# A change to a kernel

A Trainium2 kernel in Tile for eight cores. Each change is traced through the code before it is run; then its result is given, and at the end why.

## The inputs

From the reference program:

~~~python
kernel_name = 'mk_prb_d1_jaxref_r8_554655'
~~~

The reference program's inputs, by name, type and shape, before any split over the cores:

~~~text
L0_attn_hidden_states: bfloat16 [4, 512, 256]
L0_attn_Wi: bfloat16 [256, 256]
L0_attn_Wf: bfloat16 [256, 256]
L0_attn_Wg: bfloat16 [256, 256]
L0_attn_Wo: bfloat16 [256, 256]
L0_attn_gnorm_w: bfloat16 [256]
L0_ffn_w_router: bfloat16 [256, 128]
L0_ffn_w_gate: bfloat16 [256, 1024]
L0_ffn_w_up: bfloat16 [256, 1024]
L0_ffn_w_down: bfloat16 [128, 256]
L0_ffn_amplitudes: bfloat16 [128, 8, 2]
L0_ffn_expert_scale: bfloat16 [128]
L0_ffn_shared_w_gate: bfloat16 [256, 256]
L0_ffn_shared_w_up: bfloat16 [256, 256]
L0_ffn_shared_w_down: bfloat16 [256, 256]
~~~

## The kernel

This version passes the check below.

~~~python
from concourse import mybir, bass
from concourse.masks import make_identity
from concourse.replica_groups import logical_to_physical_core_id, get_dma_mask_from_physical, CoreAddress
F32 = mybir.dt.float32
BF = mybir.dt.bfloat16
ACT = mybir.ActivationFunctionType
OP = mybir.AluOpType
ET = mybir.EngineType
MARK = -float(2 ** 100)
def input_shard_spec():
    return {"L0_attn_hidden_states": (("core_a", "core_b"), "hbm", None)}
def route(arm, frm, to):
    base = arm.logical - arm.logical % 8
    src = logical_to_physical_core_id(base + frm, arm.node_id_4)
    dst = logical_to_physical_core_id(base + to, arm.node_id_4)
    a = CoreAddress.from_physical(dst)
    return a.pnc, a.rid, get_dma_mask_from_physical(src, dst)
def kernel(tc, ins, outs):
    nc = tc.nc
    x_d = ins["L0_attn_hidden_states"]
    out = outs[0]
    H, E, K, I = 256, 128, 8, 128
    V, A, P, G = nc.vector, nc.scalar, nc.tensor, nc.gpsimd
    with (
        tc.sbuf_pool(name="sb", bufs=1) as sb,
        tc.psum_pool(name="pm", bufs=8) as pm,
        tc.manual_schedule(engines={ET.PE, ET.DVE, ET.Activation, ET.Pool, ET.SP}),
    ):
        def T(name, shape, dt=BF):
            return sb.tile(shape, dt, name=name)
        def PS(shape, dt=F32):
            return pm.tile(shape, dt, name="mm")
        carry = T("carry", [128, 2])
        every = [T(f"every{j}", [128, 8, H]) for j in range(2)]
        x = T("x", [128, 2, H])
        wr = T("wr", [128, 2, E])
        wf = T("wf", [128, 2, H])
        wi = T("wi", [128, 2, H])
        wg = T("wg", [128, 2, H])
        wo = T("wo", [128, 2, H])
        gn = T("gn", [128, 2])
        amp = T("amp", [128, K, 2])
        esc = T("esc", [128, 1])
        wgate = T("wgate", [128, 2, K * I])
        wup = T("wup", [128, 2, K * I])
        wdn = T("wdn", [128, H])
        sg = T("sg", [128, 2, 2 * I])
        su = T("su", [128, 2, 2 * I])
        sd = T("sd", [128, 2, H])
        def kp(ap):
            return ap.rearrange("(c p) n -> p c n", p=128)
        for j in range(2):
            nc.sync.dma_start(out=x[:, j, :], in_=x_d[0, j * 128:(j + 1) * 128, :])
        nc.sync.dma_start(out=wr[:], in_=kp(ins["L0_ffn_w_router"][:, :]))
        nc.sync.dma_start(out=wf[:], in_=kp(ins["L0_attn_Wf"][:, :]))
        nc.sync.dma_start(out=wi[:], in_=kp(ins["L0_attn_Wi"][:, :]))
        nc.sync.dma_start(out=wg[:], in_=kp(ins["L0_attn_Wg"][:, :]))
        nc.sync.dma_start(out=wo[:], in_=kp(ins["L0_attn_Wo"][:, :]))
        for n in range(2):
            s = slice(n * 512, (n + 1) * 512)
            nc.sync.dma_start(out=wgate[:, :, s], in_=kp(ins["L0_ffn_w_gate"][:, s]))
            nc.sync.dma_start(out=wup[:, :, s], in_=kp(ins["L0_ffn_w_up"][:, s]))
            if n == 0:
                nc.sync.dma_start(out=esc[:], in_=ins["L0_ffn_expert_scale"][:].rearrange("(p o) -> p o", o=1))
        nc.sync.dma_start(out=sg[:], in_=kp(ins["L0_ffn_shared_w_gate"][:, :]))
        nc.sync.dma_start(out=su[:], in_=kp(ins["L0_ffn_shared_w_up"][:, :]))
        nc.sync.dma_start(out=sd[:], in_=kp(ins["L0_ffn_shared_w_down"][:, :]))
        nc.sync.dma_start(out=wdn[:], in_=ins["L0_ffn_w_down"][:, :])
        ident = T("ident", [128, 128])
        ones = T("ones", [128, 128])
        mhalf = T("mhalf", [128, 2], F32)
        warm = T("warm", [128, 1], F32)
        zc = T("zc", [128, 2, E + 4], F32)
        o = T("o", [128, 2, 256])
        V.memset(ones[:], 1.0)
        V.memset(warm[:], 0.0)
        V.memset(mhalf[:], -0.5)
        V.memset(zc[:, :, E:], 3.0e38)
        V.memset(o[:, :, 255:256], 0.0)
        make_identity(nc, ident[:])
        A.activation(out=warm[:], in_=warm[:], func=ACT.Exp)
        wps = PS([128, 128])
        def dummy(n):
            for _ in range(n):
                P.matmul(wps[:], lhsT=ones[:], rhs=ones[:], start=True, stop=True)
        dummy(18)
        with tc.collective(
            replica_groups=[list(range(8))],
            shared_outs=[carry[:], every[0][:, 1:8, :], every[1][:, 1:8, :]],
            sems=7,
        ) as cc:
            G.dma_start(out=gn[:], in_=ins["L0_attn_gnorm_w"][:].rearrange("(c p) -> p c", p=128))
            G.dma_start(out=amp[:], in_=ins["L0_ffn_amplitudes"][:, :, :])
            pid = V.partition_id()
            par = pid % 2
            st = T("st", [128, 2, 6], F32)
            mv = T("mv", [128, 2, 2], F32)
            vare = T("vare", [128, 2], F32)
            rstd = T("rstd", [128, 2], F32)
            negm = T("negm", [128, 2], F32)
            xn = T("xn", [128, 2, H])
            xT = T("xT", [128, 2, 256])
            xnT = T("xnT", [128, 2, 256])
            sbc = T("sbc", [128, E], F32)
            rep = T("rep", [128, 2, E + 4], F32)
            top = T("top", [128, 2, 8], F32)
            nb = T("nb", [128, 2], F32)
            zs = T("zs", [128, 2], F32)
            ws = T("ws", [128, 2], F32)
            ex = T("ex", [128, 2, E], F32)
            wsel = T("wsel", [128, 2, E])
            den = T("den", [128, 2], F32)
            rden = T("rden", [128, 2], F32)
            V.bn_stats(out=st[:, 0, :], in_=x[:, 0, :])
            V.bn_aggr(out=mv[:, 0, :], in_=st[:, 0, :])
            V.bn_stats(out=st[:, 1, :], in_=x[:, 1, :])
            V.tensor_scalar(out=vare[:, 0:1], in0=mv[:, 0, 1:2], scalar1=1e-5, scalar2=None, op0=OP.add)
            V.bn_aggr(out=mv[:, 1, :], in_=st[:, 1, :])
            V.tensor_scalar(out=negm[:, 0:1], in0=mv[:, 0, 0:1], scalar1=-1.0, scalar2=None, op0=OP.mult)
            V.tensor_scalar(out=vare[:, 1:2], in0=mv[:, 1, 1:2], scalar1=1e-5, scalar2=None, op0=OP.add)
            V.tensor_scalar(out=negm[:, 1:2], in0=mv[:, 1, 0:1], scalar1=-1.0, scalar2=None, op0=OP.mult)
            for j in range(2):
                G.tensor_tensor(out=rstd[:, j:j + 1], in0=vare[:, j:j + 1], in1=mhalf[:, 0:1], op=OP.pow)
            gnf = T("gnf", [128, 2], F32)
            G.tensor_scalar(out=gnf[:], in0=gn[:], scalar1=-0.25, scalar2=1.0, op0=OP.mult, op1=OP.mult)
            def wtrans(w, nm):
                wT = T(nm, [128, 2, H])
                p = PS([128, 2, H], BF)
                for c in range(2):
                    for r in range(2):
                        P.transpose(p[:, c, r * 128:(r + 1) * 128], w[:, r, c * 128:(c + 1) * 128], ident[:])
                return wT, p
            def xn_tile(j):
                p = PS([128, 2, 128], BF)
                V.tensor_scalar(out=xn[:, j, :], in0=x[:, j, :], scalar1=negm[:, j:j + 1], scalar2=rstd[:, j:j + 1], op0=OP.add, op1=OP.mult)
                for c in range(2):
                    P.transpose(p[:, c, :], xn[:, j, c * 128:(c + 1) * 128], ident[:])
                return p
            xtp = [PS([128, 2, 128], BF) for _ in range(2)]
            for j in range(2):
                for c in range(2):
                    P.transpose(xtp[j][:, c, :], x[:, j, c * 128:(c + 1) * 128], ident[:])
                A.copy(out=xT[:, :, j * 128:(j + 1) * 128], in_=xtp[j][:])
            dummy(2)
            sp = PS([128, E])
            for c in range(2):
                P.matmul(sp[:], lhsT=ones[:], rhs=wr[:, c, :], start=c == 0, stop=c == 1)
            A.copy(out=sbc[:], in_=sp[:])
            zp = PS([128, 2, E])
            for j in range(2):
                for c in range(2):
                    P.matmul(zp[:, j, :], lhsT=xT[:, c, j * 128:(j + 1) * 128], rhs=wr[:, c, :], start=c == 0, stop=c == 1)
            wfT, wfp = wtrans(wf, "wfT")
            A.copy(out=wfT[:], in_=wfp[:])
            xnp0 = xn_tile(0)
            V.scalar_tensor_tensor(out=zc[:, 0, 0:E], in0=sbc[:], scalar=negm[:, 0:1], in1=zp[:, 0, :], op0=OP.mult, op1=OP.add)
            wiT, wip = wtrans(wi, "wiT")
            A.copy(out=wiT[:], in_=wip[:])
            xnp1 = xn_tile(1)
            V.tensor_copy(out=xnT[:, :, 0:128], in_=xnp0[:])
            V.scalar_tensor_tensor(out=zc[:, 1, 0:E], in0=sbc[:], scalar=negm[:, 1:2], in1=zp[:, 1, :], op0=OP.mult, op1=OP.add)
            V.tensor_copy(out=xnT[:, :, 128:256], in_=xnp1[:])
            wgT, wgp = wtrans(wg, "wgT")
            A.copy(out=wgT[:], in_=wgp[:])
            woT, wop = wtrans(wo, "woT")
            for j in range(2):
                V.max(out=top[:, j, :], in_=zc[:, j, :])
            V.match_replace(out=rep[:, 0, :], in_to_replace=top[:, 0, :], in_values=zc[:, 0, :], imm_value=MARK)
            V.scalar_tensor_tensor(out=nb[:], in0=top[:, :, 4], scalar=-1.0, in1=rstd[:], op0=OP.mult, op1=OP.mult)
            V.match_replace(out=rep[:, 1, :], in_to_replace=top[:, 1, :], in_values=zc[:, 1, :], imm_value=MARK)
            for c in range(2):
                V.tensor_scalar(out=woT[:, c, :], in0=wop[:, c, :], scalar1=gnf[:, c:c + 1], scalar2=None, op0=OP.mult)
            tt = [T(f"tt{m}", [128, 2, 256], F32) for m in range(2)]
            gt = T("gt", [128, 2, 256], F32)
            si = T("si", [128, 2, 256], F32)
            nv = T("nv", [128, 2, 256], F32)
            o2 = T("o2", [128, 2, 256])
            ut = T("ut", [128, 2, 256])
            sgg = T("sgg", [128, 2, 256])
            def proj_half(p, q, wT, m):
                for c in range(2):
                    P.matmul(p[:, q, :], lhsT=wT[:, c, m * 128:(m + 1) * 128], rhs=xnT[:, c, :], start=c == 0, stop=c == 1)
            fi = [PS([128, 2, 256]) for _ in range(2)]
            for m in range(2):
                proj_half(fi[m], 0, wfT, m)
                proj_half(fi[m], 1, wiT, m)
            sq = T("sq", [128, K, 2], F32)
            pp = T("pp", [128, K], F32)
            ps4 = T("ps4", [128, 4], F32)
            ps2 = T("ps2", [128, 2], F32)
            ps1 = T("ps1", [128, 1], F32)
            pr = T("pr", [128, 1], F32)
            mixf = T("mixf", [128, K], F32)
            mix = T("mix", [128, K])
            G.tensor_tensor(out=sq[:], in0=amp[:], in1=amp[:], op=OP.mult)
            G.tensor_tensor(out=pp[:], in0=sq[:, :, 0], in1=sq[:, :, 1], op=OP.add)
            G.tensor_tensor(out=ps4[:], in0=pp[:, 0:4], in1=pp[:, 4:8], op=OP.add)
            G.tensor_tensor(out=ps2[:], in0=ps4[:, 0:2], in1=ps4[:, 2:4], op=OP.add)
            G.tensor_tensor(out=ps1[:], in0=ps2[:, 0:1], in1=ps2[:, 1:2], op=OP.add)
            G.tensor_scalar(out=ps1[:], in0=ps1[:], scalar1=1e-8, scalar2=1.0, op0=OP.add, op1=OP.mult)
            def gates(m):
                A.activation(out=tt[m][:], in_=fi[m][:], func=ACT.Tanh, scale=0.5)
                G.tensor_scalar(out=gt[:, m, :], in0=tt[m][:, 0, :], scalar1=0.5, scalar2=0.5, op0=OP.mult, op1=OP.add)
                V.scalar_tensor_tensor(out=si[:, m, :], in0=tt[m][:, 1, :], scalar=1.0, in1=fi[m][:, 1, :], op0=OP.add, op1=OP.mult)
                V.scalar_tensor_tensor(out=nv[:, m, :], in0=tt[m][:, 0, :], scalar=1.0, in1=si[:, m, :], op0=OP.subtract, op1=OP.mult)
            gates(0)
            gates(1)
            V.reciprocal(out=pr[:], in_=ps1[:])
            G.tensor_tensor(out=mixf[:], in0=pp[:], in1=esc[:].to_broadcast([128, K]), op=OP.mult)
            G.tensor_scalar(out=mix[:], in0=mixf[:], scalar1=pr[:, 0:1], scalar2=1.0, op0=OP.mult, op1=OP.mult)
            for j in range(2):
                A.activation(out=ex[:, j, :], in_=zc[:, j, 0:E], func=ACT.Exp, scale=rstd[:, j:j + 1], bias=nb[:, j:j + 1], accum_out=zs[:, j:j + 1])
            A.activation(out=warm[:], in_=warm[:], func=ACT.Silu)
            with tc.If(par == 0):
                for m in range(2):
                    V.tensor_tensor_scan(out=o[:, m, :], data0=gt[:, m, :], data1=nv[:, m, :], initial=0.0, op0=OP.mult, op1=OP.add)
            for j in range(2):
                V.scalar_tensor_tensor(out=wsel[:, j, :], in0=rep[:, j, 0:E], scalar=MARK, in1=ex[:, j, :], op0=OP.is_equal, op1=OP.mult, accum_out=ws[:, j:j + 1])
            V.scalar_tensor_tensor(out=den[:], in0=zs[:], scalar=1e-8, in1=ws[:], op0=OP.mult, op1=OP.add)
            V.reciprocal(out=rden[:], in_=den[:])
            for arm in tc.SwitchCoreId([ET.Pool], n=128):
                r = arm.logical % 8
                if r % 2 == 0:
                    pnc, rid, mask = route(arm, r, r + 1)
                    for m in range(2):
                        cc.remote_dma(carry[:, m:m + 1], o[:, m, 255:256], remote_sem=cc.sems[m], pid=pnc, routing_id=rid, dma_engine_mask=mask)
                else:
                    for m in range(2):
                        cc.wait_inc(cc.sems[m], bin(route(arm, r - 1, r)[2]).count("1"), acquire=[carry[:, m:m + 1]])
            def gate_up(j, n):
                tj = slice(j * 128, (j + 1) * 128)
                s = slice(n * 512, (n + 1) * 512)
                g, u = PS([128, 512]), PS([128, 512])
                for c in range(2):
                    P.matmul(g[:], lhsT=xnT[:, c, tj], rhs=wgate[:, c, s], start=c == 0, stop=c == 1)
                for c in range(2):
                    P.matmul(u[:], lhsT=xnT[:, c, tj], rhs=wup[:, c, s], start=c == 0, stop=c == 1)
                return g, u
            def mm_gu(p, w, j, n):
                for c in range(2):
                    P.matmul(p[:], lhsT=xnT[:, c, j * 128:(j + 1) * 128], rhs=w[:, c, n * 512:(n + 1) * 512], start=c == 0, stop=c == 1)
            def act(nm, g):
                sgt = T("sgt" + nm, [128, 512])
                A.activation(out=sgt[:], in_=g[:], func=ACT.Silu)
                return sgt
            def mul(nm, sgt, u):
                bas = T("bas" + nm, [128, 4, 128])
                V.tensor_tensor(out=bas[:].rearrange("p a b -> p (a b)"), in0=sgt[:], in1=u[:], op=OP.mult)
                return bas
            def mul_c(nm, sgt, u, j):
                bas = T("bas" + nm, [128, 4, 128])
                for k in range(4):
                    V.scalar_tensor_tensor(out=bas[:, k, :], in0=u[:, k * 128:(k + 1) * 128], scalar=cj[:, j, 4 + k:5 + k],
                                           in1=sgt[:, k * 128:(k + 1) * 128], op0=OP.mult, op1=OP.mult)
                return bas
            g00, u00 = gate_up(0, 0)
            g01, u01 = gate_up(0, 1)
            hg = PS([128, 2, 256])
            for m in range(2):
                proj_half(hg, m, sg, m)
            wtp = PS([128, 2, 128], BF)
            for j in range(2):
                P.transpose(wtp[:, j, :], wsel[:, j, :], ident[:])
            wselT = T("wselT", [128, 2, 128])
            A.copy(out=wselT[:], in_=wtp[:])
            hu = PS([128, 2, 256])
            for m in range(2):
                proj_half(hu, m, su, m)
            cp = PS([128, 2, K])
            for j in range(2):
                P.matmul(cp[:, j, :], lhsT=wselT[:, j, :], rhs=mix[:], start=True, stop=True)
            cj = T("cj", [128, 2, K], F32)
            V.tensor_tensor(out=cj[:], in0=cp[:], in1=rden[:].unsqueeze(2).to_broadcast([128, 2, K]), op=OP.mult)
            sgt00 = act("00", g00)
            sgt01 = act("01", g01)
            shg = T("shg", [128, 2, 256])
            hT = T("hT", [128, 2, 256])
            A.activation(out=shg[:], in_=hg[:], func=ACT.Silu)
            bas00 = mul("00", sgt00, u00)
            with tc.If(par == 1):
                init = T("init", [128, 2], F32)
                V.tensor_copy(out=init[:], in_=carry[:])
                for m in range(2):
                    V.tensor_tensor_scan(out=o[:, m, :], data0=gt[:, m, :], data1=nv[:, m, :], initial=init[:, m:m + 1], op0=OP.mult, op1=OP.add)
            bas01 = mul("01", sgt01, u01)
            gp = PS([128, 2, 256])
            for m in range(2):
                proj_half(gp, m, wgT, m)
            A.activation(out=sgg[:], in_=gp[:], func=ACT.Silu)
            g10, u10 = gate_up(1, 0)
            sgt10 = act("10", g10)
            diag = {}
            for j, n in ((0, 0), (0, 1), (1, 0), (1, 1)):
                diag[j, n] = T(f"diag{j}{n}", [128, 4, 128])
                G.tensor_tensor(out=diag[j, n][:], in0=ident[:].unsqueeze(1).to_broadcast([128, 4, 128]),
                                in1=cj[:, j, n * 4:n * 4 + 4].unsqueeze(2).to_broadcast([128, 4, 128]), op=OP.mult)
            g11, u11 = gate_up(1, 1)
            sgt11 = act("11", g11)
            tjs = [slice(j * 128, (j + 1) * 128) for j in range(2)]
            rs = T("rs", [128, 2], F32)
            rse = T("rse", [128, 2], F32)
            mT = T("mT", [128, 2, 128])
            fs, fins = [], []
            ub = T("ub", [128, 512])
            A.copy(out=ub[:], in_=u11[:])
            for c in range(2):
                A.activation(out=o2[:, c, :], in_=o[:, c, :], func=ACT.Square)
            for j in range(2):
                V.tensor_tensor(out=ut[:, :, tjs[j]], in0=o[:, :, tjs[j]], in1=sgg[:, :, tjs[j]], op=OP.mult)
            V.tensor_tensor(out=hT[:], in0=shg[:], in1=hu[:], op=OP.mult)
            def combo(mp, j, n, b):
                for k in range(4):
                    P.matmul(mp[:], lhsT=b[:, k, :], rhs=diag[j, n][:, k, :], start=(n == 0 and k == 0), stop=(n == 1 and k == 3))
            def down_pre(j):
                f = PS([128, H])
                P.matmul(f[:], lhsT=ident[:], rhs=x[:, j, :], start=True, stop=False)
                for c in range(2):
                    P.matmul(f[:], lhsT=hT[:, c, tjs[j]], rhs=sd[:, c, :], start=False, stop=False)
                fs.append(f)
            down_pre(0)
            down_pre(1)
            mp0 = PS([128, 128])
            combo(mp0, 0, 0, bas00)
            combo(mp0, 0, 1, bas01)
            A.copy(out=mT[:, 0, :], in_=mp0[:])
            fx = T("fx", [128, 2, H], F32)
            rp = PS([128, 2])
            for j in range(2):
                for c in range(2):
                    P.matmul(rp[:, j:j + 1], lhsT=o2[:, c, tjs[j]], rhs=ones[:, 0:1], start=c == 0, stop=c == 1)
            V.tensor_scalar(out=rse[:], in0=rp[:], scalar1=0.0625 / H, scalar2=1e-5, op0=OP.mult, op1=OP.add)
            G.tensor_tensor(out=rs[:], in0=rse[:], in1=mhalf[:], op=OP.pow)
            aps = []
            for j in range(2):
                ap = PS([128, H])
                for c in range(2):
                    P.matmul(ap[:], lhsT=ut[:, c, tjs[j]], rhs=woT[:, c, :], start=c == 0, stop=c == 1)
                aps.append(ap)
            P.matmul(fs[0][:], lhsT=mT[:, 0, :], rhs=wdn[:], start=False, stop=True)
            A.copy(out=fx[:, 0, :], in_=fs[0][:])
            A.activation(out=fx[:, 1, :], in_=aps[1][:], func=ACT.Copy, scale=rs[:, 1:2])
            bas10 = mul("10", sgt10, u10)
            bas11 = mul("11", sgt11, ub)
            mp1 = PS([128, 128])
            combo(mp1, 1, 0, bas10)
            combo(mp1, 1, 1, bas11)
            A.copy(out=mT[:, 1, :], in_=mp1[:])
            P.matmul(fs[1][:], lhsT=mT[:, 1, :], rhs=wdn[:], start=False, stop=True)
            fins += [every[j][:, 0, :] for j in range(2)]
            V.scalar_tensor_tensor(out=fins[0], in0=aps[0][:], scalar=rs[:, 0:1], in1=fx[:, 0, :], op0=OP.mult, op1=OP.add)
            V.tensor_tensor(out=fins[1], in0=fx[:, 1, :], in1=fs[1][:], op=OP.add)
            def tot(arm, ranks):
                return sum(bin(route(arm, q, 0)[2]).count("1") for q in ranks)
            pieces = ((0, (0, 1)), (0, (2, 3, 4, 5)), (0, (6, 7)), (1, (0, 1, 2, 3)), (1, (4, 5, 6, 7)))
            for arm in tc.SwitchCoreId([ET.Pool], n=128):
                r = arm.logical % 8
                if r:
                    for j in range(2):
                        g = [p[0] == j and r in p[1] for p in pieces].index(True)
                        pnc, rid, mask = route(arm, r, 0)
                        cc.remote_dma(every[j][:, r, :], fins[j], remote_sem=cc.sems[2 + g], pid=pnc, routing_id=rid, dma_engine_mask=mask)
                else:
                    for g, (j, q) in enumerate(pieces):
                        lo = max(q[0], 1)
                        cc.wait_inc(cc.sems[2 + g], tot(arm, [p for p in q if p]), acquire=[every[j][:, lo:q[-1] + 1, :]])
        o_v = out[:, :, :].flatten().rearrange("(r j p h) -> j p r h", j=2, p=128, h=H)
        spid = nc.sync.partition_id()
        with tc.If(spid == 0):
            for j, q in pieces:
                s = slice(q[0], q[-1] + 1)
                nc.sync.dma_start(out=o_v[j, :, s, :], in_=every[j][:, s, :])
~~~

## The check

Each version is built for the chip and then run in the instruction-level simulator with its race detector on. The run must end, and the outputs must be finite and agree with the reference within bounds. A version can fail by a data race, a semaphore race, a deadlock, NaN or inf, wrong values, a read of memory that it has not written, or a refusal by the build. The simulator fills memory that was never written with NaN and refuses most reads of bytes that still belong to an earlier tile. Tile gives a tile its slot at its first write; tiles of one tag take their slots in the order in which the code first writes them, while other ready work may be reordered; a deadlock over slots is found when the kernel is built.

## Change 1, to the kernel above

~~~diff
--- before.py
+++ after.py
@@ -215,7 +215,7 @@
                 for m in range(2):
                     V.tensor_tensor_scan(out=o[:, m, :], data0=gt[:, m, :], data1=nv[:, m, :], initial=0.0, op0=OP.mult, op1=OP.add)
             for j in range(2):
-                V.scalar_tensor_tensor(out=wsel[:, j, :], in0=rep[:, j, 0:E], scalar=MARK, in1=ex[:, j, :], op0=OP.is_equal, op1=OP.mult, accum_out=ws[:, j:j + 1])
+                G.scalar_tensor_tensor(out=wsel[:, j, :], in0=rep[:, j, 0:E], scalar=MARK, in1=ex[:, j, :], op0=OP.is_equal, op1=OP.mult, accum_out=ws[:, j:j + 1])
             V.scalar_tensor_tensor(out=den[:], in0=zs[:], scalar=1e-8, in1=ws[:], op0=OP.mult, op1=OP.add)
             V.reciprocal(out=rden[:], in_=den[:])
             for arm in tc.SwitchCoreId([ET.Pool], n=128):
@@ -255,98 +255,99 @@
                 return bas
             g00, u00 = gate_up(0, 0)
             g01, u01 = gate_up(0, 1)
-            hg = PS([128, 2, 256])
+            gp = PS([128, 2, 256])
             for m in range(2):
-                proj_half(hg, m, sg, m)
+                proj_half(gp, m, wgT, m)
             wtp = PS([128, 2, 128], BF)
             for j in range(2):
                 P.transpose(wtp[:, j, :], wsel[:, j, :], ident[:])
             wselT = T("wselT", [128, 2, 128])
             A.copy(out=wselT[:], in_=wtp[:])
-            hu = PS([128, 2, 256])
-            for m in range(2):
-                proj_half(hu, m, su, m)
+            g10 = PS([128, 512])
+            mm_gu(g10, wgate, 1, 0)
             cp = PS([128, 2, K])
             for j in range(2):
                 P.matmul(cp[:, j, :], lhsT=wselT[:, j, :], rhs=mix[:], start=True, stop=True)
             cj = T("cj", [128, 2, K], F32)
             V.tensor_tensor(out=cj[:], in0=cp[:], in1=rden[:].unsqueeze(2).to_broadcast([128, 2, K]), op=OP.mult)
+            diag = {}
+            for j, n in ((0, 0), (0, 1), (1, 0), (1, 1)):
+                diag[j, n] = T(f"diag{j}{n}", [128, 4, 128])
+                G.tensor_tensor(out=diag[j, n][:], in0=ident[:].unsqueeze(1).to_broadcast([128, 4, 128]),
+                                in1=cj[:, j, n * 4:n * 4 + 4].unsqueeze(2).to_broadcast([128, 4, 128]), op=OP.mult)
             sgt00 = act("00", g00)
             sgt01 = act("01", g01)
-            shg = T("shg", [128, 2, 256])
-            hT = T("hT", [128, 2, 256])
-            A.activation(out=shg[:], in_=hg[:], func=ACT.Silu)
+            u10 = PS([128, 512])
+            mm_gu(u10, wup, 1, 0)
             bas00 = mul("00", sgt00, u00)
+            g11, u11 = gate_up(1, 1)
+            A.activation(out=sgg[:], in_=gp[:], func=ACT.Silu)
+            sgt10 = act("10", g10)
+            ub0 = T("ub0", [128, 512])
+            A.copy(out=ub0[:], in_=u10[:])
+            sgt11 = act("11", g11)
             with tc.If(par == 1):
                 init = T("init", [128, 2], F32)
                 V.tensor_copy(out=init[:], in_=carry[:])
                 for m in range(2):
                     V.tensor_tensor_scan(out=o[:, m, :], data0=gt[:, m, :], data1=nv[:, m, :], initial=init[:, m:m + 1], op0=OP.mult, op1=OP.add)
             bas01 = mul("01", sgt01, u01)
-            gp = PS([128, 2, 256])
+            for c in range(2):
+                A.activation(out=o2[:, c, :], in_=o[:, c, :], func=ACT.Square)
+            ub1 = T("ub1", [128, 512])
+            A.copy(out=ub1[:], in_=u11[:])
+            hg, hu = PS([128, 2, 256]), PS([128, 2, 256])
             for m in range(2):
-                proj_half(gp, m, wgT, m)
-            A.activation(out=sgg[:], in_=gp[:], func=ACT.Silu)
-            g10, u10 = gate_up(1, 0)
-            sgt10 = act("10", g10)
-            diag = {}
-            for j, n in ((0, 0), (0, 1), (1, 0), (1, 1)):
-                diag[j, n] = T(f"diag{j}{n}", [128, 4, 128])
-                G.tensor_tensor(out=diag[j, n][:], in0=ident[:].unsqueeze(1).to_broadcast([128, 4, 128]),
-                                in1=cj[:, j, n * 4:n * 4 + 4].unsqueeze(2).to_broadcast([128, 4, 128]), op=OP.mult)
-            g11, u11 = gate_up(1, 1)
-            sgt11 = act("11", g11)
+                proj_half(hg, m, sg, m)
+            for m in range(2):
+                proj_half(hu, m, su, m)
             tjs = [slice(j * 128, (j + 1) * 128) for j in range(2)]
             rs = T("rs", [128, 2], F32)
             rse = T("rse", [128, 2], F32)
             mT = T("mT", [128, 2, 128])
-            fs, fins = [], []
-            ub = T("ub", [128, 512])
-            A.copy(out=ub[:], in_=u11[:])
-            for c in range(2):
-                A.activation(out=o2[:, c, :], in_=o[:, c, :], func=ACT.Square)
+            shg = T("shg", [128, 2, 256])
+            hT = T("hT", [128, 2, 256])
             for j in range(2):
                 V.tensor_tensor(out=ut[:, :, tjs[j]], in0=o[:, :, tjs[j]], in1=sgg[:, :, tjs[j]], op=OP.mult)
+            rp = PS([128, 2])
+            for j in range(2):
+                for c in range(2):
+                    P.matmul(rp[:, j:j + 1], lhsT=o2[:, c, tjs[j]], rhs=ones[:, 0:1], start=c == 0, stop=c == 1)
+            V.tensor_scalar(out=rse[:], in0=rp[:], scalar1=0.0625 / H, scalar2=1e-5, op0=OP.mult, op1=OP.add)
+            G.tensor_tensor(out=rs[:], in0=rse[:], in1=mhalf[:], op=OP.pow)
+            A.activation(out=shg[:], in_=hg[:], func=ACT.Silu)
+            bas10 = mul("10", sgt10, ub0)
+            bas11 = mul("11", sgt11, ub1)
             V.tensor_tensor(out=hT[:], in0=shg[:], in1=hu[:], op=OP.mult)
             def combo(mp, j, n, b):
                 for k in range(4):
                     P.matmul(mp[:], lhsT=b[:, k, :], rhs=diag[j, n][:, k, :], start=(n == 0 and k == 0), stop=(n == 1 and k == 3))
-            def down_pre(j):
-                f = PS([128, H])
-                P.matmul(f[:], lhsT=ident[:], rhs=x[:, j, :], start=True, stop=False)
-                for c in range(2):
-                    P.matmul(f[:], lhsT=hT[:, c, tjs[j]], rhs=sd[:, c, :], start=False, stop=False)
-                fs.append(f)
-            down_pre(0)
-            down_pre(1)
             mp0 = PS([128, 128])
             combo(mp0, 0, 0, bas00)
             combo(mp0, 0, 1, bas01)
             A.copy(out=mT[:, 0, :], in_=mp0[:])
-            fx = T("fx", [128, 2, H], F32)
-            rp = PS([128, 2])
-            for j in range(2):
-                for c in range(2):
-                    P.matmul(rp[:, j:j + 1], lhsT=o2[:, c, tjs[j]], rhs=ones[:, 0:1], start=c == 0, stop=c == 1)
-            V.tensor_scalar(out=rse[:], in0=rp[:], scalar1=0.0625 / H, scalar2=1e-5, op0=OP.mult, op1=OP.add)
-            G.tensor_tensor(out=rs[:], in0=rse[:], in1=mhalf[:], op=OP.pow)
             aps = []
             for j in range(2):
                 ap = PS([128, H])
                 for c in range(2):
                     P.matmul(ap[:], lhsT=ut[:, c, tjs[j]], rhs=woT[:, c, :], start=c == 0, stop=c == 1)
                 aps.append(ap)
-            P.matmul(fs[0][:], lhsT=mT[:, 0, :], rhs=wdn[:], start=False, stop=True)
-            A.copy(out=fx[:, 0, :], in_=fs[0][:])
-            A.activation(out=fx[:, 1, :], in_=aps[1][:], func=ACT.Copy, scale=rs[:, 1:2])
-            bas10 = mul("10", sgt10, u10)
-            bas11 = mul("11", sgt11, ub)
+            fs = [PS([128, H]) for _ in range(2)]
+            for j in range(2):
+                P.matmul(fs[j][:], lhsT=ident[:], rhs=x[:, j, :], start=True, stop=False)
+            P.matmul(fs[0][:], lhsT=mT[:, 0, :], rhs=wdn[:], start=False, stop=False)
             mp1 = PS([128, 128])
             combo(mp1, 1, 0, bas10)
             combo(mp1, 1, 1, bas11)
             A.copy(out=mT[:, 1, :], in_=mp1[:])
+            for j in range(2):
+                for c in range(2):
+                    P.matmul(fs[j][:], lhsT=hT[:, c, tjs[j]], rhs=sd[:, c, :], start=False, stop=(j == 0 and c == 1))
             P.matmul(fs[1][:], lhsT=mT[:, 1, :], rhs=wdn[:], start=False, stop=True)
-            fins += [every[j][:, 0, :] for j in range(2)]
+            fx = T("fx", [128, 2, H], F32)
+            A.copy(out=fx[:, 0, :], in_=fs[0][:])
+            A.activation(out=fx[:, 1, :], in_=aps[1][:], func=ACT.Copy, scale=rs[:, 1:2])
+            fins = [every[j][:, 0, :] for j in range(2)]
             V.scalar_tensor_tensor(out=fins[0], in0=aps[0][:], scalar=rs[:, 0:1], in1=fx[:, 0, :], op0=OP.mult, op1=OP.add)
             V.tensor_tensor(out=fins[1], in0=fx[:, 1, :], in1=fs[1][:], op=OP.add)
             def tot(arm, ranks):
~~~

### Trace

1. Hunks in the diff's order.
 - `wsel` loop: engine changes from `V` to `G`. Operands are `wsel`, `rep`, `ex`, and `ws` through `accum_out`.
 - The first projection after `g01, u01` is now `gp`/`wgT` instead of `hg`/`sg`. The `hu` projection before `cp` becomes `g10` through `mm_gu`.
 - The `diag` loop on Pool moves up, directly after `cj`.
 - `u10` and `g11, u11` move up. `sgg`, `sgt10`, `ub0` and `sgt11` come before the `par == 1` block.
 - `o2`, `ub1`, `hg`, `hu` follow `bas01`. `ub` becomes `ub0` and `ub1`.
 - `rp`, `rse`, `rs`, `shg`, `bas10`, `bas11`, `hT` are reordered.
 - `down_pre` is removed. `fs` is two tiles, with the `sd` matmuls after `mp1`. `fx` and `fins` move later.

2. Slots first. Every PSUM tile has the tag "mm" and there are 8 slots. The first-write order is: 1 wps, 2 xtp0, 3 xtp1, 4 sp, 5 zp, 6 wfp, 7 xnp0, 8 wip, 9 xnp1, 10 wgp, 11 wop, 12 fi0, 13 fi1, 14 g00, 15 u00, 16 g01, 17 u01, 18 gp, 19 wtp, 20 g10, 21 cp, 22 u10, 23 g11, 24 u11, 25 hg, 26 hu, 27 rp, 28 mp0, 29 ap0, 30 ap1, 31 fs0, 32 fs1, 33 mp1. Through wop the code is unchanged.

3. Can `cp` find a slot? Tiles 14 to 21 number exactly eight, so there is room for all of them once fi0 and fi1 are gone. Their last reader is `V.scalar_tensor_tensor(out=si[:, m, :] ...)`, which stands before all of them and needs only `tt`. `wtp` is also drained by `A.copy(out=wselT[:], ...)` before `cp`. There is room.

4. Middle trips, checking for each new tile that the eighth-previous one goes, which is enough for a slot. For u10 that is g00, read by `sgt00`, printed earlier. For g11 it is u00, read by `bas00`; on VectorE that follows `cj`, whose `cp` matmul is ahead of g11 on TensorE. For u11 it is g01, read by `sgt01`. No TensorE work behind these is needed to free them.

5. Last trips, by the same check. For hg it is u01, read by `bas01`, behind the `par == 1` block; that block waits for `carry`, which Pool acquires in the earlier switch. For hu it is gp (`sgg`), for rp wtp, for mp0 g10 (`sgt10`), for ap0 cp, for ap1 u10. u10 is read by `A.copy(out=ub0[:], in_=u10[:])`. For fs0 it is g11 (`sgt11`), for fs1 u11 (`ub1`), for mp1 hg (`shg`). Each reader is printed before the new tile's first write.

6. Does the cross-engine order form a cycle? VectorE runs cj, bas00, the odd scan, bas01, ut, rse, bas10, bas11, hT. rse waits for rp, which waits for `o2` on ScalarE, which waits for the scan: all earlier. ScalarE's `shg` waits for hg on TensorE, which waits for bas01 at most. TensorE's `combo(mp0, ...)` waits for `diag`, which waits for `cj`. The chain only points backwards.

7. Does `wsel` on Pool hold up the exchange? It precedes `SwitchCoreId` and needs `ex` and `rep`, both local. An even core then sends `o[:, m, 255:256]`, written in the even scan, which needs no `wsel`. An odd core waits only after its own `wsel`. `rden` on VectorE waits for `ws` from Pool, and Pool's `wsel` waits for nothing from after `rden`. No deadlock follows.

8. Semaphores: `cc.sems[0]` and `[1]` carry the exchange and `[2]` to `[6]` the five pieces. None of those lines changes, and the count of 7 stands.

9. Accumulation in `fs`. fs0 receives ident (start=True), wdn (stop=False), then sd for c=0 and c=1 with stop at `j == 0 and c == 1`. fs1 receives ident, sd twice, then wdn with stop=True. PSUM tiles pad to one bank, so fs1's start cannot clear fs0's bits; the Trainium skill's PSUM page limits that clear to one bank. mT[:, 0] is copied before fs0's wdn, and mT[:, 1] before fs1's. `fx[:, 0]` reads fs0 after its stop in code order. The sums equal the old ones.

10. `cp` and `rp` each place two groups in one bank. In `rp`, column 0 has finished both c steps before column 1 starts, so the bit clear costs nothing. `cp` has single-matmul groups on separate columns.

11. New names: `ub0` is written from u10 and read by `bas10`; `ub1` from u11 and read by `bas11`. `gp` reads `wgT`, copied from `wgp` far earlier. `shg` and `hT` are created before use, and `fins` precedes the final ops. `mul` passes SBUF `ub0` as `u`, which is legal. SBUF growth is 1 KiB per partition.

12. Now the operands of the moved instruction. `rep`, `ex`, `wsel` and `ws` are all `T(...)` tiles in SBUF, so the Pool ban on PSUM is respected. `ws` is F32, so the sum is not low precision.

13. The instruction itself: is a three-operand op with `accum_out` available on Pool? The Trainium skill describes the accumulator as VectorE state that a separate accumulator read writes out, and gives ScalarE one too. Its GPSIMD reference describes SPMD loops over each core's partitions, with `tensor_tensor`, memset, copy and the like, and mentions no accumulator output. It does not say outright that the form is forbidden.

14. The printed kernel is suggestive. Beside its DMAs, the printed `G.` lines give Pool only `tensor_tensor` and `tensor_scalar`, and every Pool `tensor_scalar` carries a dummy second operation, `scalar2=1.0 ... op1=OP.mult`, where VectorE uses `scalar2=None`. Pool forms appear to be narrower than VectorE's. No printed Pool instruction has an `accum_out`; every such line sits on `V` or `A`. This question stays open, leaning towards refusal.

15. Weighing: slots, order, accumulation flags, semaphores and names all close. The one access without a closing line is `G.scalar_tensor_tensor(..., accum_out=ws[:, j:j + 1])`, an accumulator output on an engine for which none is described. If it is unsupported, the build refuses it before anything runs. If it is supported, the version should pass. The forecast leans slightly to refusal, with real uncertainty.

Verdict before the run: the build refuses it (chance of passing: 42 in 100).

### Result

The version was refused by the build.

~~~text
ValueError: I-324: Engine Pool is invalid for TensorScalarPtr instruction. Must be DVE. A scalar_tensor_tensor runs only on the Vector engine (DVE), and the compiler refuses the program. Use nc.vector.scalar_tensor_tensor
~~~

## Trying a fix

Steps 13 to 15 found this fault. The message's TensorScalarPtr instruction on Engine Pool is `G.scalar_tensor_tensor(out=wsel[:, j, :], ...)`. The op itself is limited to DVE, whether or not it has `accum_out`. It is the only such Pool call, so only its engine goes back to `V`.

~~~diff
--- before.py
+++ after.py
@@ -216,5 +216,5 @@
                     V.tensor_tensor_scan(out=o[:, m, :], data0=gt[:, m, :], data1=nv[:, m, :], initial=0.0, op0=OP.mult, op1=OP.add)
             for j in range(2):
-                G.scalar_tensor_tensor(out=wsel[:, j, :], in0=rep[:, j, 0:E], scalar=MARK, in1=ex[:, j, :], op0=OP.is_equal, op1=OP.mult, accum_out=ws[:, j:j + 1])
+                V.scalar_tensor_tensor(out=wsel[:, j, :], in0=rep[:, j, 0:E], scalar=MARK, in1=ex[:, j, :], op0=OP.is_equal, op1=OP.mult, accum_out=ws[:, j:j + 1])
             V.scalar_tensor_tensor(out=den[:], in0=zs[:], scalar=1e-8, in1=ws[:], op0=OP.mult, op1=OP.add)
             V.reciprocal(out=rden[:], in_=den[:])
~~~

The restored line is the one the passing kernel built, and `wsel` waits only for `rep` and `ex`, both earlier. The 33 PSUM tiles still follow a backwards-pointing order over 8 slots. The refusal may have hidden a fault in the reordered part, such as a slot cycle, or wrong values because `ub0` now rounds `u10` to bf16. The old `ub` did the same to `u11`, so that risk is small. Chance of passing: 90 in 100.

The patched version passed the check.

The run confirms that `wsel` on `V` cures the fault and that the reordering passes with it; the patched version was not run on a chip. It gives up moving the selection to Pool. "Steps 13 to 15 found this fault" is too generous: they found the line, but step 15 blamed "an accumulator output on an engine for which none is described", and the message refuses the operation itself.

## Why change 1 failed

The message supplies the deciding rule: an operation may be issued only from an engine that has it, and a `scalar_tensor_tensor` belongs to the Vector engine alone. It mentions neither an accumulator output nor the operands' memory. In the passing kernel every printed line of this form stood on `V`, which kept the rule. The refusal comes at the build, so no wait or race was ever tried.

On a chip. The build refuses this version, so no program exists and nothing reaches a chip.

The trace in hindsight. The verdict was right, its reason only partly. Steps 13 to 15 found the right line but took the accumulator output as the doubtful part, and step 15 leaned to refusal because no text described it on Pool.

Step 14 is false where it says "every Pool `tensor_scalar` carries a dummy second operation, `scalar2=1.0 ... op1=OP.mult`". In `gates`, the Pool line has `scalar1=0.5, scalar2=0.5`, `op0=OP.mult, op1=OP.add`, a real addition.

Step 9's "The sums equal the old ones" is true only up to rounding. The terms of fs0 are added in another order, and `ub0` rounds u10 to bf16 before it reaches fs1 through `bas10`.

Step 5 is false where it says of `carry` "which Pool acquires in the earlier switch". `cc.wait_inc` only declares that the semaphore will gain a count, and by default it executes nothing on Pool; the later `V.tensor_copy(out=init[:], in_=carry[:])` waits for the count. Step 7's "An odd core waits only after its own `wsel`" holds, but not through Pool's order before `SwitchCoreId`: that copy stands on VectorE behind `den`, which needs `ws` from the `wsel` line.

The slot recount, 33 tiles over 8 slots, agrees, and the patched version passed with that order.

To carry over. When an operation is moved to another engine's namespace, check that this operation is allowed on that engine at all, before its operands: here the message restricts `scalar_tensor_tensor` to the Vector engine.
